# A change to a kernel

A Trainium2 kernel in Tile for eight cores. Each change is traced through the code before it is run; then its result is given, and at the end why.

## The inputs

From the reference program:

~~~python
kernel_name = 'mk_sandwich_d1_jaxref_r8_21cedd'
_drawn_inputs = setup_float32
def setup_float32(seed: int=0):
    np.random.seed(seed)
    _w = jnp.asarray
    def _L0_attn_setup():
        import jax, jax.numpy as jnp
        import numpy as np
        B, S, H_DIM = (2, 256, 256)
        N_HEADS, D_HEAD = (16, 128)
        key = jax.random.key(0)
        k1, k2, k3 = jax.random.split(key, 3)
        x = jax.random.normal(k1, (B, S, H_DIM), dtype=jnp.float32)
        w_qkv = jax.random.normal(k2, (H_DIM, 3 * N_HEADS * D_HEAD), dtype=jnp.float32) * 0.02
        w_o = jax.random.normal(k3, (N_HEADS * D_HEAD, H_DIM), dtype=jnp.float32) * 0.02
        return {'x': x, 'w_qkv': w_qkv, 'w_o': w_o}
    _L0_attn_in = _L0_attn_setup()
    def _L0_ffn_setup():
        import jax, jax.numpy as jnp
        import numpy as np
        EPS = 1e-08
        def _bit_quant(w):
            scale = jnp.maximum(jnp.mean(jnp.abs(w)), EPS)
            w_ternary = jnp.clip(jnp.round(w / scale), -1.0, 1.0)
            return w + jax.lax.stop_gradient(w_ternary - w)
        key = jax.random.key(0)
        k = jax.random.split(key, 5)
        emb, dff = (256, 1024)
        B, S = (4, 256)
        x = jax.random.normal(k[0], (B, S, emb), dtype=jnp.float32)
        w1 = jax.random.normal(k[1], (dff, emb), dtype=jnp.float32) * 0.02
        b1 = jax.random.normal(k[2], (dff,), dtype=jnp.float32) * 0.02
        w2 = jax.random.normal(k[3], (emb, dff), dtype=jnp.float32) * 0.02
        b2 = jax.random.normal(k[4], (emb,), dtype=jnp.float32) * 0.02
        return {'x': x, 'w1': w1, 'b1': b1, 'w2': w2, 'b2': b2}
    _L0_ffn_in = _L0_ffn_setup()
    _d = {'L0_attn_x': _L0_attn_in['x'], 'L0_attn_w_qkv': _L0_attn_in['w_qkv'], 'L0_attn_w_o': _L0_attn_in['w_o'], 'L0_ffn_w1': _L0_ffn_in['w1'], 'L0_ffn_b1': _L0_ffn_in['b1'], 'L0_ffn_w2': _L0_ffn_in['w2'], 'L0_ffn_b2': _L0_ffn_in['b2']}
    _x0 = _d['L0_attn_x']
    _d['L0_attn_x'] = jax.random.normal(jax.random.fold_in(jax.random.key(0), 1), (1, 2048, 256), dtype=_x0.dtype)
    del _x0
    return _d
def setup_float32(seed=0):
    import zlib
    import numpy as np
    out = dict(_drawn_inputs(seed))
    spreads = {}
    factors = {'L0_ffn_b1': 64.0, 'L0_ffn_b2': 64.0}
    for name, (base, spread) in spreads.items():
        noise = np.random.default_rng([zlib.crc32(name.encode()), seed]).standard_normal(out[name].shape)
        drawn = base * np.exp(spread * noise) if base else spread * noise
        out[name] = jnp.asarray(drawn.astype(out[name].dtype))
    for name, factor in factors.items():
        out[name] = (out[name] * factor).astype(out[name].dtype)
    return out
def setup_inputs():
    return {k: jnp.asarray(v).astype(jnp.bfloat16) for k, v in setup_float32(0).items()}
~~~

## The kernel

This version passes the check below.

~~~python
import concourse.bass as bass
import concourse.tile as tile
from concourse import mybir
from concourse.masks import make_identity
from concourse.kernels.custom_comms.mesh import (
    tile_mesh_allgather_device,
    tile_mesh_alltoall_device,
)
F32 = mybir.dt.float32
BF16 = mybir.dt.bfloat16
I32 = mybir.dt.int32
ACTF = mybir.ActivationFunctionType
ALU = mybir.AluOpType
AX = mybir.AxisListType
ET = mybir.EngineType
GROUPS = [list(range(8))]
EPS = 1e-5
MAGIC = 12582912.0
SC = 1.0 / float(128) ** 0.5
def input_shard_spec():
    return {"L0_attn_x": (None, ("core_a", "core_b", "hbm"), None)}
def kernel(tc, ins, outs):
    nc = tc.nc
    x, wqkv, wo = ins["L0_attn_x"], ins["L0_attn_w_qkv"], ins["L0_attn_w_o"]
    w1, b1, w2, b2 = (ins["L0_ffn_" + k] for k in ("w1", "b1", "w2", "b2"))
    x, wqkv, wo, w1, w2 = x[:, :, :], wqkv[:, :], wo[:, :], w1[:, :], w2[:, :]
    b1, b2 = b1[:], b2[:]
    out = outs[0][:, :, :]
    V, A, PE, G = nc.vector, nc.scalar, nc.tensor, nc.gpsimd
    with (
        tc.sbuf_pool(name="const", bufs=1) as cp,
        tc.sbuf_pool(name="ppool", bufs=7) as pp,
        tc.sbuf_pool(name="work", bufs=4) as wk,
        tc.psum_pool(name="ps", bufs=3) as ps,
        tc.psum_pool(name="psm", bufs=1) as psm,
        tc.manual_schedule(engines={ET.PE, ET.Activation, ET.DVE, ET.Pool, ET.SP}),
    ):
        def S(shape, dt, name):
            return cp.tile(shape, dt, name=name)
        pid = nc.sync.partition_id()
        xs = S([128, 2, 256], BF16, "xs")
        xv = x.flatten().rearrange("(p t h) -> p t h", p=128, t=2)
        nc.sync.dma_start(out=xs[:, 0, :], in_=xv[:, 0, :])
        nc.scalar.dma_start(out=xs[:, 1, :], in_=xv[:, 1, :])
        A.preload_act_table_set("natural_log_exp_and_others")
        wqk = S([128, 2, 2, 256], BF16, "wqk")
        wv4 = wqkv.rearrange("(kt p) (s f) -> p kt s f", p=128, s=3)
        for s in range(2):
            nc.sync.dma_start(out=wqk[:, :, s, :], in_=wv4[:, :, s, bass.ds(pid * 256, 256)])
        wv = [S([128, 2, 1024], BF16, f"wv{i}") for i in range(2)]
        nc.sync.dma_start(out=wv[0][:], in_=wv4[:, :, 2, 0:1024])
        wot = S([128, 16, 256], BF16, "wot")
        w1t = S([128, 8, 256], BF16, "w1t")
        w2t = S([128, 2, 1024], BF16, "w2t")
        b1t = S([1, 1024], BF16, "b1t")
        b2t = S([1, 256], BF16, "b2t")
        ident = S([128, 128], BF16, "ident")
        make_identity(nc, ident[:])
        epst = S([128, 1], F32, "epst")
        V.memset(epst[:], EPS)
        ones_row = S([1, 256], BF16, "ones_row")
        V.memset(ones_row[:], 1.0)
        ones_mat = S([128, 128], F32, "ones_mat")
        V.memset(ones_mat[:], 1.0 / (1024 * 256))
        def rstd(var, name):
            ln = wk.tile([128, 1], F32, name=name + "_ln")
            A.activation(ln[:], var, ACTF.Ln, bias=epst[:])
            rs = wk.tile([128, 1], F32, name=name + "_rs")
            A.activation(rs[:], ln[:], ACTF.Exp, scale=-0.5)
            return rs
        def stats(src, name):
            st = wk.tile([128, 6], F32, name=name + "_st")
            V.bn_stats(out=st[:], in_=src)
            mv = wk.tile([128, 2], F32, name=name + "_mv")
            V.bn_aggr(out=mv[:], in_=st[:])
            return mv
        xoT = S([128, 2, 2, 128], BF16, "xoT")
        xg = [S([128, 8, 2, 128], BF16, f"xg{j}") for j in range(2)]
        xn = S([128, 2, 256], BF16, "xn")
        mvs = [stats(xs[:, j, :], "l0") for j in range(2)]
        rss = [rstd(mvs[j][:, 1:2], "l0") for j in range(2)]
        mine = [S([128, 2, 128], BF16, f"mine{j}") for j in range(2)]
        for j in range(2):
            V.tensor_scalar(out=xn[:, j, :], in0=xs[:, j, :], scalar1=mvs[j][:, 0:1], scalar2=rss[j][:],
                            op0=ALU.subtract, op1=ALU.mult)
            tp = ps.tile([128, 2, 128], BF16, name="tp", tag="s")
            for kt in range(2):
                PE.transpose(tp[:, kt, :], xn[:, j, 128 * kt:128 * kt + 128], ident[:])
            V.tensor_copy(mine[j][:], tp[:])
            A.copy(xoT[:, :, j, :], tp[:])
            tile_mesh_allgather_device(tc, xg[j][:].rearrange("p r k f -> p r (k f)"),
                                       mine[j][:].rearrange("p k f -> p (k f)"),
                                       "R p f -> S p R f", replica_groups=GROUPS)
        qT = S([128, 2, 2048], BF16, "qT")
        kT = S([128, 2, 2048], BF16, "kT")
        def proj(s, h, c, eng, tag):
            dst = (qT, kT)[s]
            pool = ps if tag == "s" else psm
            pq = pool.tile([128, 512], F32, name="pq", tag=tag)
            for kt in range(2):
                PE.matmul(pq[:], lhsT=wqk[:, kt, s, 128 * h:128 * h + 128],
                          rhs=xg[c // 2][:, 4 * (c % 2):4 * (c % 2) + 4, kt, :], start=kt == 0, stop=kt == 1)
            d = dst[:, h, 512 * c:512 * c + 512]
            return lambda: (A.copy(d, pq[:]) if eng == "A" else V.tensor_copy(d, pq[:]))
        vT = S([128, 16, 256], BF16, "vT")
        def vwork(h, eng, tag):
            pool = ps if tag == "s" else psm
            pv = pool.tile([128, 2, 256], F32, name="pv", tag=tag)
            for i in range(2):
                w = wv[(h + i) // 8]
                o = 128 * ((h + i) % 8)
                for kt in range(2):
                    PE.matmul(pv[:, i, :], lhsT=w[:, kt, o:o + 128], rhs=xoT[:, kt, :, :],
                              start=kt == 0, stop=kt == 1)
            d = vT[:, h:h + 2, :]
            return lambda: (A.copy(d, pv[:]) if eng == "A" else V.tensor_copy(d, pv[:]))
        Y = S([128, 16, 2, 256], BF16, "Y")
        def ywork(h):
            py = psm.tile([128, 2, 256], F32, name="py", tag="m")
            for j in range(2):
                PE.matmul(py[:, j, :], lhsT=vT[:, h, 128 * j:128 * j + 128], rhs=wot[:, h, :], start=True, stop=True)
            return lambda: V.tensor_copy(Y[:, h, :, :], py[:])
        w1T = S([128, 2, 8, 128], BF16, "w1T")
        w2T = S([128, 8, 256], BF16, "w2T")
        w1q = S([128, 2048], BF16, "w1q")
        w2q = S([128, 2048], BF16, "w2q")
        def tern_scale(w, name):
            asum = S([128, 1], F32, name + "as")
            V.tensor_reduce(asum[:], w, AX.X, ALU.add, apply_absolute_value=True)
            pt = psm.tile([128, 1], F32, name="pt", tag="m")
            PE.matmul(pt[:], lhsT=ones_mat[:], rhs=asum[:], start=True, stop=True)
            sc_ = S([128, 1], F32, name + "sc")
            inv = S([128, 1], F32, name + "inv")
            nsc = S([128, 1], F32, name + "nsc")
            def fin():
                V.tensor_scalar(out=sc_[:], in0=pt[:], scalar1=1e-8, scalar2=None, op0=ALU.max)
                V.reciprocal(inv[:], sc_[:])
                V.tensor_scalar(out=nsc[:], in0=sc_[:], scalar1=-1.0, scalar2=None, op0=ALU.mult)
            return fin, sc_, inv, nsc
        def tern_quant(w, dst, sc_, inv, nsc):
            cl = wk.tile([128, 2048], F32, name="cl", bufs=1)
            G.tensor_scalar(out=cl[:], in0=w, scalar1=sc_[:], scalar2=nsc[:], op0=ALU.min, op1=ALU.max)
            G.tensor_scalar(out=cl[:], in0=cl[:], scalar1=inv[:], scalar2=MAGIC, op0=ALU.mult, op1=ALU.add)
            G.tensor_scalar(out=dst[:], in0=cl[:], scalar1=-MAGIC, scalar2=1.0, op0=ALU.add, op1=ALU.mult)
        def w1tr(kt):
            tp = psm.tile([128, 8, 128], BF16, name="tpw", tag="m")
            for ft in range(8):
                PE.transpose(tp[:, ft, :], w1q[:, ft * 256 + kt * 128:ft * 256 + kt * 128 + 128], ident[:])
            return lambda: V.tensor_copy(w1T[:, kt, :, :], tp[:])
        def w2tr(g):
            tp = psm.tile([128, 4, 2, 128], BF16, name="tpw2", tag="m")
            for i in range(4):
                for dt in range(2):
                    ft = 4 * g + i
                    PE.transpose(tp[:, i, dt, :], w2q[:, dt * 1024 + ft * 128:dt * 1024 + ft * 128 + 128], ident[:])
            return lambda: V.tensor_copy(w2T[:, 4 * g:4 * g + 4, :].rearrange("p i (dt d) -> p i dt d", dt=2), tp[:])
        for h in range(0, 8, 2):
            vwork(h, "A" if h % 4 else "V", "s")()
        proj(1, 0, 0, "V", "s")()
        proj(0, 0, 0, "A", "s")()
        proj(1, 0, 1, "V", "s")()
        G.tensor_copy(wv[1][0:1, 0, 0:1], xg[1][0:1, 0, 0, 0:1])
        nc.sync.dma_start(out=wv[1][:], in_=wv4[:, :, 2, 1024:2048])
        nc.sync.dma_start(out=wot[:], in_=wo.rearrange("(h d) n -> d h n", d=128))
        nc.sync.dma_start(out=w1t[:], in_=w1.rearrange("(t p) d -> p t d", p=128))
        nc.sync.dma_start(out=w2t[:], in_=w2.rearrange("(t p) f -> p t f", p=128))
        nc.sync.dma_start(out=b1t[:], in_=b1.unsqueeze(0))
        nc.sync.dma_start(out=b2t[:], in_=b2.unsqueeze(0))
        cacc = psm.tile([128, 32], F32, name="cacc", tag="cacc")
        csend = [S([128, 8, 2], F32, f"csend{h}") for h in range(2)]
        crecv = [S([128, 8, 2], F32, f"crecv{h}") for h in range(2)]
        sc_t, P_t, rz_t, zp_t = {}, {}, {}, {}
        state = {"first": True}
        def scores(s):
            i, half = divmod(s, 2)
            h, q = divmod(i, 16)
            sc = ps.tile([128, 1024], F32, name="sc", tag="s")
            for jj in range(2):
                o = 1024 * half + 512 * jj
                PE.matmul(sc[:, 512 * jj:512 * jj + 512], lhsT=qT[:, h, 128 * q:128 * q + 128],
                          rhs=kT[:, h, o:o + 512], start=True, stop=True)
            sc_t[s] = sc
        def on_act(i):
            return i < 2 or i % 16 >= 14 or i % 3 == 2
        def expo(s):
            i, half = divmod(s, 2)
            if half == 0:
                P_t[i] = pp.tile([128, 2048], BF16, name="P")
                if on_act(i):
                    zp_t[i] = wk.tile([128, 2], F32, name="zp", bufs=6)
            kw = dict(accum_out=zp_t[i][:, half:half + 1]) if on_act(i) else {}
            A.activation(P_t[i][:, 1024 * half:1024 * half + 1024], sc_t.pop(s)[:], ACTF.Exp, scale=SC, **kw)
        def zwork(i):
            z = wk.tile([128, 1], F32, name="z")
            if on_act(i):
                V.tensor_tensor(z[:], zp_t[i][:, 0:1], zp_t[i][:, 1:2], ALU.add)
            else:
                zs = wk.tile([128, 2048], BF16, name="zs", bufs=1)
                V.tensor_scalar(out=zs[:], in0=P_t[i][:], scalar1=1.0, scalar2=0.0, op0=ALU.mult, op1=ALU.add,
                                accum_out=z[:])
            rzb = wk.tile([128, 1], BF16, name="rzb", bufs=6)
            with nc.allow_low_precision("bf16 matmul operand"):
                V.reciprocal(rzb[:], z[:])
            rz_t[i] = rzb
        def colsum(i):
            h, q = divmod(i, 16)
            P, rzb = P_t.pop(i), rz_t.pop(i)
            for t in range(16):
                PE.matmul(cacc[:, 16 * h + t:16 * h + t + 1], lhsT=P[:, 128 * t:128 * t + 128],
                          rhs=rzb[:], start=state["first"], stop=q == 15, skip_group_check=True)
                state["first"] = False
        def send(h):
            V.tensor_copy(csend[h][:].rearrange("p r j -> p j r"), cacc[:, 16 * h:16 * h + 16].rearrange("p (j r) -> p j r", j=2))
            tile_mesh_alltoall_device(tc, crecv[h][:], csend[h][:], replica_groups=GROUPS)
        hold = {}
        def ts1():
            fin, *hold["w1"] = tern_scale(w1t[:].rearrange("p t d -> p (t d)"), "w1")
            return fin
        def ts2():
            tern_quant(w1t[:].rearrange("p t d -> p (t d)"), w1q, *hold["w1"])
            fin, *hold["w2"] = tern_scale(w2t[:].rearrange("p t f -> p (t f)"), "w2")
            return fin
        def tq2():
            tern_quant(w2t[:].rearrange("p t f -> p (t f)"), w2q, *hold["w2"])
            return lambda: None
        fill = []
        fill += [(4, lambda: proj(0, 0, 1, "V", "m"))]
        fill += [(4, lambda h=h: vwork(h, "V", "m")) for h in (8, 10)]
        fill += [(4, lambda: proj(0, 0, 2, "V", "m"))]
        fill += [(4, lambda h=h: vwork(h, "V", "m")) for h in (12, 14)]
        fill += [(4, lambda: proj(0, 0, 3, "V", "m"))]
        fill += [(4, lambda c=c: proj(1, 1, c, "V", "m")) for c in range(4)]
        fill += [(4, lambda: proj(0, 1, 0, "V", "m"))]
        fill += [(4, ts1), (4, ts2), (4, tq2)]
        fill += [(4, lambda h=h: ywork(h)) for h in range(0, 5)]
        fill += [(4, lambda c=c: proj(0, 1, c, "V", "m")) for c in (1, 2, 3)]
        fill += [(4, lambda h=h: ywork(h)) for h in range(5, 10)]
        fill += [(4, lambda kt=kt: w1tr(kt)) for kt in range(2)]
        fill += [(4, lambda g=g: w2tr(g)) for g in range(2)]
        fill += [(4, lambda h=h: ywork(h)) for h in range(10, 16)]
        po_h = {}
        def diagA(j):
            if j == 0:
                po_h["po"] = psm.tile([128, 2, 256], F32, name="po", tag="m")
            po = po_h["po"]
            for hh in range(8):
                dg = wk.tile([128, 128], BF16, name="dg", bufs=8)
                V.tensor_scalar(out=dg[:], in0=ident[:], scalar1=crecv[0][:, hh, j:j + 1], scalar2=None, op0=ALU.mult)
                PE.matmul(po[:, j, :], lhsT=dg[:], rhs=Y[:, 2 * hh, j, :], start=(hh == 0 and j == 0), stop=False,
                          skip_group_check=True)
            return lambda: None
        fill += [(56, lambda: diagA(0)), (58, lambda: diagA(1))]
        LAG = 3
        scores(0)
        proj(1, 0, 2, "V", "s")()
        proj(1, 0, 3, "A", "s")()
        scores(1)
        pend = None
        for s in range(64):
            i, half = divmod(s, 2)
            if s + 2 < 64:
                scores(s + 2)
            expo(s)
            if half == 0 and i >= LAG:
                colsum(i - LAG)
                if i - LAG == 15:
                    send(0)
            if pend is not None:
                pend()
                pend = None
            if half == 0 and i >= 1:
                zwork(i - 1)
            if fill and s >= fill[0][0]:
                if half == 1 or on_act(i - 1) or len(fill) > (64 - s) * 0.72:
                    pend = fill.pop(0)[1]()
        if pend is not None:
            pend()
        for f in fill:
            f[1]()()
        zwork(31)
        for i in range(32 - LAG, 32):
            colsum(i)
        send(1)
        po = po_h["po"]
        x1 = S([128, 2, 256], F32, "x1")
        x2 = S([128, 2, 256], BF16, "x2")
        ph = [ps.tile([128, 8, 128], F32, name=f"ph{j}", tag="s") for j in range(2)]
        for j in range(2):
            for ft in range(8):
                PE.matmul(ph[j][:, ft, :], lhsT=b1t[:, 128 * ft:128 * ft + 128], rhs=ones_row[:, 0:128],
                          start=ft % 4 == 0, stop=False, skip_group_check=True)
        for j in range(2):
            for hh in range(8):
                dg = wk.tile([128, 128], BF16, name="dg", bufs=8)
                c = crecv[1][:, hh, j:j + 1]
                if j == 0 or hh < 3:
                    V.tensor_scalar(out=dg[:], in0=ident[:], scalar1=c, scalar2=None, op0=ALU.mult)
                else:
                    A.activation(dg[:], ident[:], ACTF.Copy, scale=c)
                PE.matmul(po[:, j, :], lhsT=dg[:], rhs=Y[:, 2 * hh + 1, j, :], start=False, stop=hh == 7,
                          skip_group_check=True)
        nmr = [None, None]
        for j in range(2):
            mv = stats(po[:, j, :], "l1")
            rs = rstd(mv[:, 1:2], "l1")
            V.scalar_tensor_tensor(out=x1[:, j, :], in0=po[:, j, :], scalar=rs[:], in1=xs[:, j, :], op0=ALU.mult, op1=ALU.add)
            nmr[j] = wk.tile([128, 1], F32, name="nmr")
            V.tensor_tensor(nmr[j][:], mv[:, 0:1], rs[:], ALU.mult)
        x2T = [S([128, 2, 128], BF16, f"x2T{j}") for j in range(2)]
        for j in range(2):
            mv = stats(x1[:, j, :], "l2")
            rs = rstd(mv[:, 1:2], "l2")
            V.tensor_scalar(out=x2[:, j, :], in0=x1[:, j, :], scalar1=mv[:, 0:1], scalar2=rs[:],
                            op0=ALU.subtract, op1=ALU.mult)
            tp = psm.tile([128, 2, 128], BF16, name="tp2", tag="m")
            for kt in range(2):
                PE.transpose(tp[:, kt, :], x2[:, j, 128 * kt:128 * kt + 128], ident[:])
            V.tensor_copy(x2T[j][:], tp[:])
            G.tensor_scalar(out=x1[:, j, :], in0=x1[:, j, :], scalar1=nmr[j][:], scalar2=None, op0=ALU.subtract)
        A.preload_act_table_set("gelu_and_others")
        gT = [S([128, 8, 128], BF16, f"gT{j}") for j in range(2)]
        for j in range(2):
            for ft in range(8):
                for kt in range(2):
                    PE.matmul(ph[j][:, ft, :], lhsT=w1T[:, kt, ft, :], rhs=x2T[j][:, kt, :], start=False, stop=kt == 1,
                              skip_group_check=True)
            A.activation(gT[j][:], ph[j][:], ACTF.Gelu)
        A.preload_act_table_set("natural_log_exp_and_others")
        res = [S([128, 256], BF16, f"res{j}") for j in range(2)]
        every = [S([128, 8, 256], BF16, f"every{j}") for j in range(2)]
        ov = out.flatten().rearrange("(r p t h) -> t p r h", r=8, p=128, t=2)
        pf = psm.tile([128, 2, 256], F32, name="pf", tag="cacc")
        for j in range(2):
            PE.matmul(pf[:, j, :], lhsT=ones_row[:, 0:128], rhs=b2t[:], start=j == 0, stop=False, skip_group_check=True)
        for j in range(2):
            for ft in range(8):
                PE.matmul(pf[:, j, :], lhsT=gT[j][:, ft, :], rhs=w2T[:, ft, :], start=False, stop=ft == 7,
                          skip_group_check=True)
        for j in range(2):
            mv = stats(pf[:, j, :], "l3")
            rs = rstd(mv[:, 1:2], "l3")
            t = wk.tile([128, 256], F32, name="lt")
            V.tensor_scalar(out=t[:], in0=pf[:, j, :], scalar1=mv[:, 0:1], scalar2=rs[:],
                            op0=ALU.subtract, op1=ALU.mult)
            V.tensor_tensor(res[j][:], t[:], x1[:, j, :], ALU.add)
            tile_mesh_allgather_device(tc, every[j][:], res[j][:], "R p f -> S p R f", replica_groups=GROUPS)
            nc.sync.dma_start(out=ov[j], in_=every[j][:])
~~~

## The check

Each version is built for the chip and then run in the instruction-level simulator with its race detector on. The run must end, and the outputs must be finite and agree with the reference within bounds. A version can fail by a data race, a semaphore race, a deadlock, NaN or inf, wrong values, a read of memory that it has not written, or a refusal by the build. The simulator fills memory that was never written with NaN and refuses most reads of bytes that still belong to an earlier tile. Tile gives a tile its slot at its first write; tiles of one tag take their slots in the order in which the code first writes them, while other ready work may be reordered; a deadlock over slots is found when the kernel is built. The race detector takes semaphore waits and drains, with what follows from them, as order. Queue order serves between TensorE's matmuls and transposes, except in the row-tile case below; on another engine it does not order a compute instruction's write after an earlier compute instruction's read, whatever the distance. It also counts as data races, when nothing orders them, two engines on one PSUM bank and 32-partition quadrant, reads included; two matmuls from different row tiles of one tiling mode into one bank and quadrant; and two Pool instructions in which different Q7 cores both read or both write the same 16 partitions, the cores being counted from each operand's start partition. A wait on an engine's compute instruction covers its earlier compute instructions. Most reads of SBUF or PSUM bytes last written under another tensor's name are refused, padding included.

## Change 1, to the kernel above

~~~diff
--- before.py
+++ after.py
@@ -29,20 +29,22 @@
     V, A, PE, G = nc.vector, nc.scalar, nc.tensor, nc.gpsimd
     with (
         tc.sbuf_pool(name="const", bufs=1) as cp,
-        tc.sbuf_pool(name="ppool", bufs=7) as pp,
+        tc.sbuf_pool(name="ppool", bufs=8) as pp,
         tc.sbuf_pool(name="work", bufs=4) as wk,
         tc.psum_pool(name="ps", bufs=3) as ps,
-        tc.psum_pool(name="psm", bufs=1) as psm,
+        tc.psum_pool(name="psm", bufs=2) as psm,
         tc.manual_schedule(engines={ET.PE, ET.Activation, ET.DVE, ET.Pool, ET.SP}),
     ):
         def S(shape, dt, name):
             return cp.tile(shape, dt, name=name)
-        pid = nc.sync.partition_id()
         xs = S([128, 2, 256], BF16, "xs")
         xv = x.flatten().rearrange("(p t h) -> p t h", p=128, t=2)
         nc.sync.dma_start(out=xs[:, 0, :], in_=xv[:, 0, :])
         nc.scalar.dma_start(out=xs[:, 1, :], in_=xv[:, 1, :])
         A.preload_act_table_set("natural_log_exp_and_others")
+        pid = nc.sync.partition_id()
+        w1t = S([128, 8, 256], BF16, "w1t")
+        nc.sync.dma_start(out=w1t[:], in_=w1.rearrange("(t p) d -> p t d", p=128))
         wqk = S([128, 2, 2, 256], BF16, "wqk")
         wv4 = wqkv.rearrange("(kt p) (s f) -> p kt s f", p=128, s=3)
         for s in range(2):
@@ -50,7 +52,6 @@
         wv = [S([128, 2, 1024], BF16, f"wv{i}") for i in range(2)]
         nc.sync.dma_start(out=wv[0][:], in_=wv4[:, :, 2, 0:1024])
         wot = S([128, 16, 256], BF16, "wot")
-        w1t = S([128, 8, 256], BF16, "w1t")
         w2t = S([128, 2, 1024], BF16, "w2t")
         b1t = S([1, 1024], BF16, "b1t")
         b2t = S([1, 256], BF16, "b2t")
@@ -83,24 +84,26 @@
         for j in range(2):
             V.tensor_scalar(out=xn[:, j, :], in0=xs[:, j, :], scalar1=mvs[j][:, 0:1], scalar2=rss[j][:],
                             op0=ALU.subtract, op1=ALU.mult)
+        for j in range(2):
             tp = ps.tile([128, 2, 128], BF16, name="tp", tag="s")
             for kt in range(2):
                 PE.transpose(tp[:, kt, :], xn[:, j, 128 * kt:128 * kt + 128], ident[:])
             V.tensor_copy(mine[j][:], tp[:])
-            A.copy(xoT[:, :, j, :], tp[:])
             tile_mesh_allgather_device(tc, xg[j][:].rearrange("p r k f -> p r (k f)"),
                                        mine[j][:].rearrange("p k f -> p (k f)"),
-                                       "R p f -> S p R f", replica_groups=GROUPS)
+                                       "R p f -> S p R f", replica_groups=GROUPS, stream=f"xg{j}")
+            A.copy(xoT[:, :, j, :], tp[:])
         qT = S([128, 2, 2048], BF16, "qT")
         kT = S([128, 2, 2048], BF16, "kT")
-        def proj(s, h, c, eng, tag):
+        def proj(s, h, c, eng, tag, lo=0, hi=4):
             dst = (qT, kT)[s]
             pool = ps if tag == "s" else psm
-            pq = pool.tile([128, 512], F32, name="pq", tag=tag)
+            n = 128 * (hi - lo)
+            pq = pool.tile([128, n], F32, name="pq", tag=tag)
             for kt in range(2):
                 PE.matmul(pq[:], lhsT=wqk[:, kt, s, 128 * h:128 * h + 128],
-                          rhs=xg[c // 2][:, 4 * (c % 2):4 * (c % 2) + 4, kt, :], start=kt == 0, stop=kt == 1)
-            d = dst[:, h, 512 * c:512 * c + 512]
+                          rhs=xg[c // 2][:, 4 * (c % 2) + lo:4 * (c % 2) + hi, kt, :], start=kt == 0, stop=kt == 1)
+            d = dst[:, h, 512 * c + 128 * lo:512 * c + 128 * hi]
             return lambda: (A.copy(d, pq[:]) if eng == "A" else V.tensor_copy(d, pq[:]))
         vT = S([128, 16, 256], BF16, "vT")
         def vwork(h, eng, tag):
@@ -122,55 +125,58 @@
             return lambda: V.tensor_copy(Y[:, h, :, :], py[:])
         w1T = S([128, 2, 8, 128], BF16, "w1T")
         w2T = S([128, 8, 256], BF16, "w2T")
-        w1q = S([128, 2048], BF16, "w1q")
-        w2q = S([128, 2048], BF16, "w2q")
-        def tern_scale(w, name):
-            asum = S([128, 1], F32, name + "as")
-            V.tensor_reduce(asum[:], w, AX.X, ALU.add, apply_absolute_value=True)
-            pt = psm.tile([128, 1], F32, name="pt", tag="m")
-            PE.matmul(pt[:], lhsT=ones_mat[:], rhs=asum[:], start=True, stop=True)
-            sc_ = S([128, 1], F32, name + "sc")
-            inv = S([128, 1], F32, name + "inv")
-            nsc = S([128, 1], F32, name + "nsc")
-            def fin():
-                V.tensor_scalar(out=sc_[:], in0=pt[:], scalar1=1e-8, scalar2=None, op0=ALU.max)
-                V.reciprocal(inv[:], sc_[:])
-                V.tensor_scalar(out=nsc[:], in0=sc_[:], scalar1=-1.0, scalar2=None, op0=ALU.mult)
-            return fin, sc_, inv, nsc
-        def tern_quant(w, dst, sc_, inv, nsc):
-            cl = wk.tile([128, 2048], F32, name="cl", bufs=1)
-            G.tensor_scalar(out=cl[:], in0=w, scalar1=sc_[:], scalar2=nsc[:], op0=ALU.min, op1=ALU.max)
-            G.tensor_scalar(out=cl[:], in0=cl[:], scalar1=inv[:], scalar2=MAGIC, op0=ALU.mult, op1=ALU.add)
-            G.tensor_scalar(out=dst[:], in0=cl[:], scalar1=-MAGIC, scalar2=1.0, op0=ALU.add, op1=ALU.mult)
-        def w1tr(kt):
-            tp = psm.tile([128, 8, 128], BF16, name="tpw", tag="m")
+        w1r = S([128, 2, 8, 128], BF16, "w1r")
+        w2r = S([128, 8, 256], BF16, "w2r")
+        def w1tr(kt, eng, pool, tag):
+            tp = pool.tile([128, 8, 128], BF16, name="tpw", tag=tag)
             for ft in range(8):
-                PE.transpose(tp[:, ft, :], w1q[:, ft * 256 + kt * 128:ft * 256 + kt * 128 + 128], ident[:])
-            return lambda: V.tensor_copy(w1T[:, kt, :, :], tp[:])
+                PE.transpose(tp[:, ft, :], w1t[:, ft, kt * 128:kt * 128 + 128], ident[:])
+            return lambda: (A.copy(w1r[:, kt, :, :], tp[:]) if eng == "A" else V.tensor_copy(w1r[:, kt, :, :], tp[:]))
         def w2tr(g):
             tp = psm.tile([128, 4, 2, 128], BF16, name="tpw2", tag="m")
             for i in range(4):
                 for dt in range(2):
                     ft = 4 * g + i
-                    PE.transpose(tp[:, i, dt, :], w2q[:, dt * 1024 + ft * 128:dt * 1024 + ft * 128 + 128], ident[:])
-            return lambda: V.tensor_copy(w2T[:, 4 * g:4 * g + 4, :].rearrange("p i (dt d) -> p i dt d", dt=2), tp[:])
+                    PE.transpose(tp[:, i, dt, :], w2t[:, dt, ft * 128:ft * 128 + 128], ident[:])
+            return lambda: V.tensor_copy(w2r[:, 4 * g:4 * g + 4, :].rearrange("p i (dt d) -> p i dt d", dt=2), tp[:])
+        asum = [S([128, 2], F32, f"asum{i}") for i in range(2)]
+        def tern_sum(k, w, half):
+            V.tensor_reduce(asum[k][:, half:half + 1], w[:, 1024 * half:1024 * half + 1024], AX.X, ALU.add,
+                            apply_absolute_value=True)
+            return lambda: None
+        def tern_quant(k, w, dst):
+            pt = psm.tile([128, 1], F32, name="pt", tag="m")
+            for half in range(2):
+                PE.matmul(pt[:], lhsT=ones_mat[:], rhs=asum[k][:, half:half + 1], start=half == 0, stop=half == 1)
+            sc_ = S([128, 1], F32, f"tsc{k}")
+            inv = S([128, 1], F32, f"tinv{k}")
+            def fin():
+                V.tensor_scalar(out=sc_[:], in0=pt[:], scalar1=1e-8, scalar2=None, op0=ALU.max)
+                V.reciprocal(inv[:], sc_[:])
+                cl = wk.tile([128, 2048], F32, name="cl", bufs=1)
+                G.tensor_scalar(out=cl[:], in0=w, scalar1=inv[:], scalar2=MAGIC, op0=ALU.mult, op1=ALU.add)
+                G.tensor_scalar(out=cl[:], in0=cl[:], scalar1=-MAGIC, scalar2=1.0, op0=ALU.add, op1=ALU.mult)
+                G.tensor_scalar(out=dst, in0=cl[:], scalar1=1.0, scalar2=-1.0, op0=ALU.min, op1=ALU.max)
+            return fin
+        w1rv, w1qv = (t[:].rearrange("p k t f -> p (k t f)") for t in (w1r, w1T))
+        w2rv, w2qv = (t[:].rearrange("p t d -> p (t d)") for t in (w2r, w2T))
+        w1tr(0, "A", psm, "m")()
+        w1tr(1, "A", psm, "m")()
         for h in range(0, 8, 2):
             vwork(h, "A" if h % 4 else "V", "s")()
-        proj(1, 0, 0, "V", "s")()
-        proj(0, 0, 0, "A", "s")()
+        proj(0, 0, 0, "V", "s", 0, 1)()
+        proj(1, 0, 0, "A", "s")()
         proj(1, 0, 1, "V", "s")()
         G.tensor_copy(wv[1][0:1, 0, 0:1], xg[1][0:1, 0, 0, 0:1])
         nc.sync.dma_start(out=wv[1][:], in_=wv4[:, :, 2, 1024:2048])
         nc.sync.dma_start(out=wot[:], in_=wo.rearrange("(h d) n -> d h n", d=128))
-        nc.sync.dma_start(out=w1t[:], in_=w1.rearrange("(t p) d -> p t d", p=128))
         nc.sync.dma_start(out=w2t[:], in_=w2.rearrange("(t p) f -> p t f", p=128))
         nc.sync.dma_start(out=b1t[:], in_=b1.unsqueeze(0))
         nc.sync.dma_start(out=b2t[:], in_=b2.unsqueeze(0))
-        cacc = psm.tile([128, 32], F32, name="cacc", tag="cacc")
+        csum = [S([128, 16], F32, f"csum{h}") for h in range(2)]
         csend = [S([128, 8, 2], F32, f"csend{h}") for h in range(2)]
         crecv = [S([128, 8, 2], F32, f"crecv{h}") for h in range(2)]
         sc_t, P_t, rz_t, zp_t = {}, {}, {}, {}
-        state = {"first": True}
         def scores(s):
             i, half = divmod(s, 2)
             h, q = divmod(i, 16)
@@ -181,7 +187,7 @@
                           rhs=kT[:, h, o:o + 512], start=True, stop=True)
             sc_t[s] = sc
         def on_act(i):
-            return i < 2 or i % 16 >= 14 or i % 3 == 2
+            return i < 3 or i % 16 >= 14 or i % 3 == 2
         def expo(s):
             i, half = divmod(s, 2)
             if half == 0:
@@ -198,32 +204,30 @@
                 zs = wk.tile([128, 2048], BF16, name="zs", bufs=1)
                 V.tensor_scalar(out=zs[:], in0=P_t[i][:], scalar1=1.0, scalar2=0.0, op0=ALU.mult, op1=ALU.add,
                                 accum_out=z[:])
-            rzb = wk.tile([128, 1], BF16, name="rzb", bufs=6)
+            rzb = wk.tile([128, 1], BF16, name="rzb", bufs=8)
             with nc.allow_low_precision("bf16 matmul operand"):
                 V.reciprocal(rzb[:], z[:])
             rz_t[i] = rzb
-        def colsum(i):
+        def colsum(i, n):
             h, q = divmod(i, 16)
-            P, rzb = P_t.pop(i), rz_t.pop(i)
-            for t in range(16):
-                PE.matmul(cacc[:, 16 * h + t:16 * h + t + 1], lhsT=P[:, 128 * t:128 * t + 128],
-                          rhs=rzb[:], start=state["first"], stop=q == 15, skip_group_check=True)
-                state["first"] = False
-        def send(h):
-            V.tensor_copy(csend[h][:].rearrange("p r j -> p j r"), cacc[:, 16 * h:16 * h + 16].rearrange("p (j r) -> p j r", j=2))
-            tile_mesh_alltoall_device(tc, crecv[h][:], csend[h][:], replica_groups=GROUPS)
-        hold = {}
-        def ts1():
-            fin, *hold["w1"] = tern_scale(w1t[:].rearrange("p t d -> p (t d)"), "w1")
+            pc = psm.tile([128, 16], F32, name="pc", tag="m")
+            for k in range(n):
+                P, rzb = P_t.pop(i + k), rz_t.pop(i + k)
+                for t in range(16):
+                    PE.matmul(pc[:, t:t + 1], lhsT=P[:, 128 * t:128 * t + 128], rhs=rzb[:],
+                              start=k == 0 and t == 0, stop=k == n - 1, skip_group_check=True)
+            def fin():
+                if q == 0:
+                    V.tensor_copy(csum[h][:], pc[:])
+                elif q + n < 16:
+                    V.tensor_tensor(csum[h][:], pc[:], csum[h][:], ALU.add)
+                else:
+                    V.tensor_tensor(csend[h][:].rearrange("p r j -> p j r"), pc[:].rearrange("p (j r) -> p j r", j=2),
+                                    csum[h][:].rearrange("p (j r) -> p j r", j=2), ALU.add)
+                    tile_mesh_alltoall_device(tc, crecv[h][:], csend[h][:], replica_groups=GROUPS, stream=f"c{h}")
             return fin
-        def ts2():
-            tern_quant(w1t[:].rearrange("p t d -> p (t d)"), w1q, *hold["w1"])
-            fin, *hold["w2"] = tern_scale(w2t[:].rearrange("p t f -> p (t f)"), "w2")
-            return fin
-        def tq2():
-            tern_quant(w2t[:].rearrange("p t f -> p (t f)"), w2q, *hold["w2"])
-            return lambda: None
         fill = []
+        fill += [(2, lambda: proj(0, 0, 0, "V", "m", 1, 4))]
         fill += [(4, lambda: proj(0, 0, 1, "V", "m"))]
         fill += [(4, lambda h=h: vwork(h, "V", "m")) for h in (8, 10)]
         fill += [(4, lambda: proj(0, 0, 2, "V", "m"))]
@@ -231,12 +235,12 @@
         fill += [(4, lambda: proj(0, 0, 3, "V", "m"))]
         fill += [(4, lambda c=c: proj(1, 1, c, "V", "m")) for c in range(4)]
         fill += [(4, lambda: proj(0, 1, 0, "V", "m"))]
-        fill += [(4, ts1), (4, ts2), (4, tq2)]
-        fill += [(4, lambda h=h: ywork(h)) for h in range(0, 5)]
+        fill += [(4, lambda: tern_sum(0, w1rv, 0)), (4, lambda: tern_sum(0, w1rv, 1)), (4, lambda: tern_quant(0, w1rv, w1qv))]
+        fill += [(4, lambda g=g: w2tr(g)) for g in range(2)]
+        fill += [(4, lambda h=h: ywork(h)) for h in range(0, 3)]
         fill += [(4, lambda c=c: proj(0, 1, c, "V", "m")) for c in (1, 2, 3)]
-        fill += [(4, lambda h=h: ywork(h)) for h in range(5, 10)]
-        fill += [(4, lambda kt=kt: w1tr(kt)) for kt in range(2)]
-        fill += [(4, lambda g=g: w2tr(g)) for g in range(2)]
+        fill += [(4, lambda h=h: ywork(h)) for h in range(3, 10)]
+        fill += [(4, lambda: tern_sum(1, w2rv, 0)), (4, lambda: tern_sum(1, w2rv, 1)), (4, lambda: tern_quant(1, w2rv, w2qv))]
         fill += [(4, lambda h=h: ywork(h)) for h in range(10, 16)]
         po_h = {}
         def diagA(j):
@@ -250,37 +254,39 @@
                           skip_group_check=True)
             return lambda: None
         fill += [(56, lambda: diagA(0)), (58, lambda: diagA(1))]
-        LAG = 3
         scores(0)
         proj(1, 0, 2, "V", "s")()
         proj(1, 0, 3, "A", "s")()
         scores(1)
-        pend = None
+        pend = []
+        done = 0
+        zdone = 0
         for s in range(64):
             i, half = divmod(s, 2)
             if s + 2 < 64:
                 scores(s + 2)
             expo(s)
-            if half == 0 and i >= LAG:
-                colsum(i - LAG)
-                if i - LAG == 15:
-                    send(0)
-            if pend is not None:
-                pend()
-                pend = None
+            for f in pend:
+                f()
+            pend = []
             if half == 0 and i >= 1:
                 zwork(i - 1)
+                zdone = i
+            if half == 1 and i - done >= 4:
+                pend.append(colsum(done, 2))
+                done += 2
             if fill and s >= fill[0][0]:
                 if half == 1 or on_act(i - 1) or len(fill) > (64 - s) * 0.72:
-                    pend = fill.pop(0)[1]()
-        if pend is not None:
-            pend()
+                    pend.append(fill.pop(0)[1]())
+        for f in pend:
+            f()
         for f in fill:
             f[1]()()
+        while done < 30:
+            colsum(done, 2)()
+            done += 2
         zwork(31)
-        for i in range(32 - LAG, 32):
-            colsum(i)
-        send(1)
+        colsum(30, 2)()
         po = po_h["po"]
         x1 = S([128, 2, 256], F32, "x1")
         x2 = S([128, 2, 256], BF16, "x2")
@@ -299,25 +305,26 @@
                     A.activation(dg[:], ident[:], ACTF.Copy, scale=c)
                 PE.matmul(po[:, j, :], lhsT=dg[:], rhs=Y[:, 2 * hh + 1, j, :], start=False, stop=hh == 7,
                           skip_group_check=True)
-        nmr = [None, None]
-        for j in range(2):
-            mv = stats(po[:, j, :], "l1")
-            rs = rstd(mv[:, 1:2], "l1")
-            V.scalar_tensor_tensor(out=x1[:, j, :], in0=po[:, j, :], scalar=rs[:], in1=xs[:, j, :], op0=ALU.mult, op1=ALU.add)
-            nmr[j] = wk.tile([128, 1], F32, name="nmr")
-            V.tensor_tensor(nmr[j][:], mv[:, 0:1], rs[:], ALU.mult)
         x2T = [S([128, 2, 128], BF16, f"x2T{j}") for j in range(2)]
-        for j in range(2):
-            mv = stats(x1[:, j, :], "l2")
-            rs = rstd(mv[:, 1:2], "l2")
-            V.tensor_scalar(out=x2[:, j, :], in0=x1[:, j, :], scalar1=mv[:, 0:1], scalar2=rs[:],
+        m1 = [stats(po[:, j, :], "l1") for j in range(2)]
+        r1 = [rstd(m1[j][:, 1:2], "l1") for j in range(2)]
+        m2, r2 = [None] * 2, [None] * 2
+        for j in range(2):
+            V.scalar_tensor_tensor(out=x1[:, j, :], in0=po[:, j, :], scalar=r1[j][:], in1=xs[:, j, :], op0=ALU.mult, op1=ALU.add)
+            m2[j] = stats(x1[:, j, :], "l2")
+            r2[j] = rstd(m2[j][:, 1:2], "l2")
+        A.preload_act_table_set("gelu_and_others")
+        for j in range(2):
+            V.tensor_scalar(out=x2[:, j, :], in0=x1[:, j, :], scalar1=m2[j][:, 0:1], scalar2=r2[j][:],
                             op0=ALU.subtract, op1=ALU.mult)
             tp = psm.tile([128, 2, 128], BF16, name="tp2", tag="m")
             for kt in range(2):
                 PE.transpose(tp[:, kt, :], x2[:, j, 128 * kt:128 * kt + 128], ident[:])
             V.tensor_copy(x2T[j][:], tp[:])
-            G.tensor_scalar(out=x1[:, j, :], in0=x1[:, j, :], scalar1=nmr[j][:], scalar2=None, op0=ALU.subtract)
-        A.preload_act_table_set("gelu_and_others")
+        for j in range(2):
+            nmr = wk.tile([128, 1], F32, name="nmr")
+            V.tensor_tensor(nmr[:], m1[j][:, 0:1], r1[j][:], ALU.mult)
+            V.tensor_scalar(out=x1[:, j, :], in0=x1[:, j, :], scalar1=nmr[:], scalar2=None, op0=ALU.subtract)
         gT = [S([128, 8, 128], BF16, f"gT{j}") for j in range(2)]
         for j in range(2):
             for ft in range(8):
@@ -329,19 +336,19 @@
         res = [S([128, 256], BF16, f"res{j}") for j in range(2)]
         every = [S([128, 8, 256], BF16, f"every{j}") for j in range(2)]
         ov = out.flatten().rearrange("(r p t h) -> t p r h", r=8, p=128, t=2)
-        pf = psm.tile([128, 2, 256], F32, name="pf", tag="cacc")
+        pf = psm.tile([128, 2, 256], F32, name="pf", tag="m")
         for j in range(2):
             PE.matmul(pf[:, j, :], lhsT=ones_row[:, 0:128], rhs=b2t[:], start=j == 0, stop=False, skip_group_check=True)
         for j in range(2):
             for ft in range(8):
                 PE.matmul(pf[:, j, :], lhsT=gT[j][:, ft, :], rhs=w2T[:, ft, :], start=False, stop=ft == 7,
                           skip_group_check=True)
-        for j in range(2):
-            mv = stats(pf[:, j, :], "l3")
-            rs = rstd(mv[:, 1:2], "l3")
+        m3 = [stats(pf[:, j, :], "l3") for j in range(2)]
+        r3 = [rstd(m3[j][:, 1:2], "l3") for j in range(2)]
+        for j in range(2):
             t = wk.tile([128, 256], F32, name="lt")
-            V.tensor_scalar(out=t[:], in0=pf[:, j, :], scalar1=mv[:, 0:1], scalar2=rs[:],
+            V.tensor_scalar(out=t[:], in0=pf[:, j, :], scalar1=m3[j][:, 0:1], scalar2=r3[j][:],
                             op0=ALU.subtract, op1=ALU.mult)
             V.tensor_tensor(res[j][:], t[:], x1[:, j, :], ALU.add)
-            tile_mesh_allgather_device(tc, every[j][:], res[j][:], "R p f -> S p R f", replica_groups=GROUPS)
+            tile_mesh_allgather_device(tc, every[j][:], res[j][:], "R p f -> S p R f", replica_groups=GROUPS, stream=f"o{j}")
             nc.sync.dma_start(out=ov[j], in_=every[j][:])
~~~

### Trace

1. The diff, hunk by hunk.
 - Pools: `ppool` goes from 7 to 8 buffers and `psm` from 1 to 2.
 - Head: `pid` moves below the x loads, and the `w1t` load moves up onto the sync queue.
 - Layer 0: the normalisation loop is split from the transposes, the allgathers gain `stream=`, and `A.copy(xoT...)` follows the gather.
 - `proj` gains `lo`, `hi` and narrows both its PSUM tile and its destination slice.
 - Ternary weights: raw weights are transposed into `w1r`, `w2r`, then summed and quantised into `w1T`, `w2T`. `w1q`, `w2q` are gone.
 - Prologue: two `w1tr` calls are added. `proj(0, 0, 0, ...)` is cut to `0, 1`, and the rest goes into `fill` at threshold 2.
 - Column sums: `cacc` is replaced by per-pair tiles `pc` (tag "m") and SBUF `csum`. `send` is folded into `fin`.
 - `on_act` covers i<3, and `rzb` has 8 buffers.
 - Main loop: `pend` becomes a list, and `colsum` runs in pairs.
 - Tail: statistics are grouped, `nmr` moves to VectorE, and `pf` uses tag "m".

2. PSUM space. The largest tag "s" tile is `sc`, 1024 fp32 = 4 KiB, two banks; three buffers take 6 banks. Tag "m" tiles are at most 2 KiB: `tpw` is 8*128*2 = 2048 B, and `py` and `po` are 2048 B. Two buffers take 2 banks, and "cacc" is gone. The total is 8 banks, which matches the Trainium skill's PSUM page. It fits.

3. SBUF. `w1r` and `w2r` add 8 KiB, `w1q` and `w2q` give 8 KiB back, and `P` adds 4 KiB. The growth is small. The larger const tiles (`Y` 16 KiB; `qT`, `kT`, `vT`, `wot`, `wv`, `xg`, `every` 8 KiB each) and the rest come to about 120 KiB. `pp` is 32 KiB and `wk` around 20 KiB, so the sum is well below 208 KiB.

4. Head and layer 0. `w1t` is created and loaded before `w1tr` reads it. `xn[:, j, :]` is written for both j before the transposes. `tp` has two readers, V and A, both traced before its slot returns. The meaning of `stream=` lies in code left out, so nothing is concluded from it.

5. Ternary path. `w1tr(kt)` transposes `w1t[:, ft, kt*128:...]` into `w1r[:, kt, ft, :]`, the order that `w1T[:, kt, ft, :]` had. The absolute sum is unchanged by transposition, and the two halves of `asum[k]` are accumulated by two matmuls into `pt`. Rounding and then clipping to ±1 equals clipping and then rounding here. The GpSimd operands `w`, `inv` and `cl` are all in SBUF. In `fill`, `w2tr` for both g precedes `tern_sum(1, ...)`, and `tern_quant` follows both halves. This path closes.

6. Column sums. The first `pc` runs at s=9 (i=4, half 1, done=0): `colsum(0, 2)` takes P 0 and 1 with `rz_t` 0 and 1, whose `zwork` ran at s=2 and s=4. Next is s=13 (i=6, done=2). At most P 2 to 6 are live, five of the eight buffers. `start` is set only at k=0, t=0. By the skill's PSUM page it clears the bits of the bank, so the other columns overwrite first and add at k=1. `fin` with q=0 writes `csum`, q=2 to 12 add to it, and q=14 writes `csend`. Each of these has one PSUM and at most one SBUF tensor input, which is legal on VectorE.

7. Tag "m" with `po` held: could three tiles be live? From `diagA(0)` on, `po` keeps one slot and only `pc` uses the other, since `diagA(1)` adds no tile. Each `pc` made in the loop is emptied by its `fin` on the next trip, and those made after the loop at once. `tp2` takes the free slot, and `pf` follows the last reads of `po`. No cycle shows.

8. `proj` split. `proj(0, 0, 0, "V", "s", 0, 1)` has n = 128, rhs `xg[0][:, 0:1, kt, :]` and destination `qT[:, 0, 0:128]`. The remainder, `proj(0, 0, 0, "V", "m", 1, 4)`, has n = 384 and destination `qT[:, 0, 128:512]`. Together they cover what one call wrote before. The question is whether columns 128:512 are written before they are first read.

9. Readers: `lhsT=qT[:, h, 128 * q:128 * q + 128]`, with `i, half = divmod(s, 2)` and `h, q = divmod(i, 16)`.
 - Before the loop: `scores(0)` and `scores(1)` have i=0, q=0 and read columns 0:128, which are written.
 - s=0: `scores(s + 2)` is `scores(2)`, with i=1, q=1. It reads `qT[:, 0, 128:256]`.
 - s=1: `scores(3)` reads the same columns.
 - s=2: `scores(4)`, with i=2, q=2, reads 256:384.
 - s=3: `scores(5)` reads 256:384.

10. Writer of those columns. `fill[0]` has threshold 2, and the test is `if fill and s >= fill[0][0]`. At s=0 and s=1 nothing is popped. At s=2, half is 0 and `on_act(0)` is true, so the entry is popped after `scores(4)`. Its matmuls are emitted then, and its copy is only appended to `pend`. The copy `V.tensor_copy(d, pq[:])` is emitted at s=3, after `scores(5)`. So four score calls, `scores(2)` to `scores(5)`, read columns that have no earlier write.

11. Could another line fill them, or could scheduling rescue them? `qT` comes from the const pool under its own name and has no memset. The only other prologue writes are the K projections into `kT`. `proj(0, 0, 1, ...)` writes columns 512 and up, later still. Dependencies are taken in the order the code traces, so the late copy becomes a write after those reads and must wait for them. All engines named in `tc.manual_schedule` also keep the written order. The reads therefore precede the write on every schedule.

12. What the read meets. `qT` gets its slot at the 0:128 write, and columns 128:256 of head 0 are bytes that no instruction has written under that name. `scores(2)` at s=0 is the first such read. The fill value is NaN, so if the read were let through, its scores and `P_t[1]` would carry NaN. The root event is the unwritten read, and it comes before any output.

13. Tail. `m1` and `r1` are kept in four-buffer tags with two uses each, so both tiles of each tag can stay live together for the later `nmr`. `x1` is subtracted in place on VectorE after `x2` has read it. `pf` is read by `stats` and then by `tensor_scalar`, both on VectorE. No earlier fault is found here.

14. Weighing. The other hunks close. The certain fault is the deferred Q projection: threshold 2 plus the delay through `pend` puts its write after `scores(2)` to `scores(5)`. It is met at the first loop trip on every schedule. The forecast is a failure by a read of never-written memory, with NaN as the alternative label for the same event.

Verdict before the run: it reads memory that it has not written, or goes out of bounds (chance of passing: 3 in 100).

### Result

The version read memory that it had not written, or went out of bounds.

~~~text
concourse.bass_interp.WorkerFailure: Worker process crashed during simulation: 1 (exit code 1), 2 (exit code 1), 3 (exit code 1), 4 (exit code 1), 8 (exit code 1)
Worker 1 raised RuntimeError: Attempt to read data for sbuf tensor qT_188 (id: 33) accessed memory that's uninitialized
(The other workers' errors are in this exception's `raised`, and on stderr.)
~~~

## Trying a fix

Step 10 found it: the message's `qT_188` (id 33) is `qT`, whose columns 128:512 of head 0 are copied only at s=3, after `scores(2)` to `scores(5)` read 128:384. The remainder projection has to run before the loop; its `xg[0]` input is ready there.

~~~diff
--- before.py
+++ after.py
@@ -228,5 +228,4 @@
             return fin
         fill = []
-        fill += [(2, lambda: proj(0, 0, 0, "V", "m", 1, 4))]
         fill += [(4, lambda: proj(0, 0, 1, "V", "m"))]
         fill += [(4, lambda h=h: vwork(h, "V", "m")) for h in (8, 10)]
@@ -256,4 +255,5 @@
         fill += [(56, lambda: diagA(0)), (58, lambda: diagA(1))]
         scores(0)
+        proj(0, 0, 0, "V", "m", 1, 4)()
         proj(1, 0, 2, "V", "s")()
         proj(1, 0, 3, "A", "s")()
~~~

All four query blocks of columns 0:512 are now written before `scores(2)`. The entry left `fill` at s=2 anyway, so from s=4 the queue still has 41 entries: columns 512 up are copied at s=5 and read at s=6, and later chunks have more room. The tile takes a free "m" slot and frees it at once. Left-out code behind `stream=` is the remaining risk, since the crash may have hidden a race there. Chance of passing: 87 in 100.

The patched version passed the check.

The run confirms that `qT` is now fully written before its readers, and that no fault lay hidden behind the crash in the simulator; the patched version was not run on a chip. The patch cures the fault: the write really precedes the reads. It gives up only the deferral of the remainder into the loop. That call now stands ahead of `scores(1)`, though it is needed only before `scores(2)`. The small first projection stays.

## Why change 1 failed

The rule is that a read needs an earlier write in the code's order, since no dependency on a later write can serve it. It comes from the check, which refuses most reads of memory never written, here the matmul's read of `qT`. In the earlier passing kernel, `proj(0, 0, 0, "A", "s")()` wrote all 512 columns before the loop. On a chip the matmul would take stale SBUF bytes as queries, giving wrong attention weights (not run).

The trace in hindsight. Steps 9 to 12 decided it. Step 6 counts "At most P 2 to 6 are live, five of the eight buffers". Later, before `colsum(4, 2)` at s=17, `expo(16)` has created P 8, so 4 to 8 are live: five again. The count stands. Two steps are worded too widely, without bearing on the verdict. In step 1, `nmr` was already computed on VectorE and `w1t` already loaded on the sync queue; what moves to VectorE is the subtraction of `nmr` from `x1`. In step 11, "The only other prologue writes" holds for the `proj` calls alone: `vwork` and `w1tr` also write there, though not into `qT`. Step 4 left `stream=` open; the patched version keeps it on the allgathers and the alltoall and passed, which settles it for the simulator. The same pass bears out step 7's finding of no cycle over the "m" slots. Step 3's totals were estimates, and the build accepted them.

To carry over. When a producer is split and part of it moved into a deferred work list, run the first loop trips by hand, counting the prefetch distance and the delay before the deferred copy is issued, and check that each slice is written before its first read.
